# A change to a kernel

A Trainium2 kernel in raw Bass. Each change is traced through the code before it is run; then its result is given, and at the end why.

## The inputs

From the reference program:

~~~python
kernel_name = 'mk_hybrid_d1_jaxref_r8_7b8462'
~~~

The reference program's inputs, by name, type and shape:

~~~text
L0_attn_a_x: float32 [2, 1024, 128]
L0_attn_a_Wq: float32 [128, 1024]
L0_attn_a_Wkv: float32 [128, 128]
L0_attn_a_Wout: float32 [1024, 128]
L0_attn_a_bout: float32 [128]
L0_attn_a_rel_emb: float32 [32, 16]
L0_attn_b_qkv_w: float32 [128, 384]
L0_attn_b_qkv_b: float32 [384]
L0_attn_b_w1_write: float32 [128, 64]
L0_attn_b_w2_write: float32 [128, 64]
L0_attn_b_w1_read: float32 [128, 64]
L0_attn_b_w2_read: float32 [128, 64]
L0_attn_b_kv_geo_w: float32 [128, 256]
L0_attn_b_out_w: float32 [128, 128]
L0_attn_b_out_b: float32 [128]
L0_attn_b_kv_gate: float32 []
L0_attn_b_mem_scale: float32 [16]
L0_attn_b_decay_logits: float32 [16]
L0_ffn_router_w: float32 [128, 8]
L0_ffn_w1: float32 [8, 128, 512]
L0_ffn_b1: float32 [8, 512]
L0_ffn_w2: float32 [8, 512, 128]
L0_ffn_b2: float32 [8, 128]
~~~

## The kernel

This version passes the check below. Parts that the changes do not touch are left out, as marked.

~~~python
import numpy as np
import concourse.bass as bass
from concourse import mybir
from contextlib import ExitStack
F32 = mybir.dt.float32
F32R = mybir.dt.float32r
BF16 = mybir.dt.bfloat16
I32 = mybir.dt.int32
ALU = mybir.AluOpType
ACT = mybir.ActivationFunctionType
AX = mybir.AxisListType
P = 128
BATCH, SEQ, D = 2, 1024, 128
TOK = BATCH * SEQ
TILES = TOK // P
QT = SEQ // P
BANK = 512
BLK = BANK // P
ORDER = (4, 2, 5, 0, 6, 1, 7, 3)
EPS = 1e-5
MASKED = 1e30
A_HEADS, A_DH = 16, 64
BUCKETS, MAX_DIST = 32, 128
BIAS_W = 2 * P
BIAS_M = P + BIAS_W - 1
B_HEADS, B_DH = 16, 8
GRP = 4
REP = P // (GRP * B_DH)
# ... lines 29 to 35 left out
        self.eng, self.sem, self.n = eng, sem, 0
# ... lines 37 to 40 left out
class Phase:
# ... lines 42 to 46 left out
    def sem(self, name):
        sem = self.ctx.enter_context(self.nc.semaphore(f"{self.name}_{name}"))
        self.used.append(sem)
        return sem
    def psum(self, name, shape):
        return self.ctx.enter_context(self.nc.psum_tensor(f"{self.name}_{name}", shape, F32))
    def sb(self, name, shape, dt=F32):
        return self.ctx.enter_context(self.nc.sbuf_tensor(f"{self.name}_{name}", shape, dt))
# ... lines 55 to 58 left out
        for sem in self.used:
            self.nc.sync.sem_clear(sem)
        return out
def layernorm(nc, name, X, xn, xnT, ident, router=None, logit=None, beside=None):
    with Phase(nc, name) as ph:
        stats, mv = ph.sb("stats", [P, TILES, 6]), ph.sb("mv", [P, TILES, 2])
        var, dev, rstd = ph.sb("var", [P, TILES]), ph.sb("dev", [P, TILES]), ph.sb("rstd", [P, TILES])
        bank = [ph.psum(f"bank{i}", [P, BANK]) for i in range(TILES // BLK)]
        chain, var_ready, dev_ready = ph.sem("chain"), ph.sem("var_ready"), ph.sem("dev_ready")
        xn_ready, turned, copied = ph.sem("xn_ready"), ph.sem("turned"), ph.sem("copied")
# ... lines 69 to 72 left out
        def _(dve):
# ... lines 74 to 81 left out
            nc.vector.tensor_scalar(var[:, :], mv[:, :, 1], EPS, None, ALU.add).then_inc(var_ready, 1)
            dve.wait_ge(dev_ready, 1)
            link(nc.vector.reciprocal(rstd[:, :], dev[:, :]))
            for i in range(TILES):
                nc.vector.tensor_scalar(xn[:, i, :], X[:, i, :], mv[:, i, 0:1], rstd[:, i:i + 1],
                                        ALU.subtract, ALU.mult).then_inc(xn_ready, 1)
        @block.scalar
        def _(act):
            act.wait_ge(var_ready, 1)
            nc.scalar.activation(dev[:, :], var[:, :], ACT.Sqrt).then_inc(dev_ready, 1)
            for g in range(TILES // BLK):
                act.wait_ge(turned, g + 1)
                b, at = g // (QT // BLK), 1 + (g % (QT // BLK)) * BANK
                nc.scalar.activation(xnT[:, b, at:at + BANK], bank[g][:, :], ACT.Copy).then_inc(copied, 1)
        @block.tensor
        def _(pe):
            for i in range(TILES):
                pe.wait_ge(xn_ready, i + 1)
                j = i % BLK
                ins = nc.tensor.transpose(bank[i // BLK][:, j * P:(j + 1) * P], xn[:, i, :], ident[:, :])
                if j == BLK - 1:
                    ins.then_inc(turned, 1)
            for i in range(TILES if router is not None else 0):
                if i % BLK == 0:
# ... lines 106 to 126 stand in the diff
    step_no, steps_before = {}, [0]
    for g in range(GROUPS):
        for i in range(steps(g)):
            step_no[g, i] = len(step_no)
        steps_before.append(len(step_no))
    def in_turn(g, j):
        if g == 0 and j == 0:
            yield "q", 0
        if 0 < g <= GROUPS:
# ... lines 136 to 146 stand in the diff
        for kind, key in in_turn(*t):
            slot[kind, key] = len(kinds)
# ... lines 149 to 172 stand in the diff
                return moved_a, step_no[key] + 1
# ... lines 174 to 189 stand in the diff
                at = 1 + tile(g) * P
                for jj in range(BLK):
                    w = (s * BLK + jj) * 2 * A_DH
                    ins = nc.tensor.matmul(dst[:, jj * P:(jj + 1) * P], wq[:, w:w + 2 * A_DH], xnT[:, b, at:at + P],
                                           start=True, stop=True)
                ins.then_inc(slot_filled, 1)
            def scores(g, j):
                b, s = place(g)
                qt, t = tile(g), g * HS + j
# ... lines 199 to 211 stand in the diff
                if i == 0:
                    pe.wait_ge(exp_done, (g + 1) * HS)
                for jj in range(BLK):
                    ins = nc.tensor.transpose(dst[:, jj * P:(jj + 1) * P], probs(g)[:, 2 * jj + half, i * P:(i + 1) * P], ident[:, :])
                ins.then_inc(slot_filled, 1)
            def values(g, i):
                b, s = place(g)
# ... lines 219 to 228 stand in the diff
                dst = open_slot(slot["r", g])
                pe.wait_ge(widened, g + 1)
                for jj in range(BLK):
                    ins = nc.tensor.transpose(dst[:, jj * P:(jj + 1) * P],
                                              wide[g % 2][:, jj * P:(jj + 1) * P], ident[:, :])
                ins.then_inc(slot_filled, 1)
            def project(g):
                b, s = place(g)
                dst = open_slot(slot["y", g])
                pe.wait_ge(scaled, g + 1)
                if g == 0:
                    pe.wait_ge(biased, 1)
                for jj in range(BLK):
                    ins = nc.tensor.matmul(dst[:, 0:P], OT[g % 2][:, jj * P:(jj + 1) * P], woa[:, s * BLK + jj, :],
                                           start=jj == 0, stop=jj == BLK - 1)
                ins.then_inc(slot_filled, 1)
            pe.wait_ge(*loaded)
            for g, j in TICKS:
                if g == 0 and j == 0:
                    queries(0)
                if g < GROUPS:
                    scores(g, j)
                if j == 0 and g >= 2:
                    values(g - 2, steps(g - 2) - 1)
                if 0 < g <= GROUPS:
                    for i in steps_at(g - 1, j):
                        turn(g - 1, i, 0)
# ... lines 256 to 300 stand in the diff
                    dve.wait_ge(widened, g - 1)
                nc.vector.reciprocal(rinv[g % 2][:, :], rowsum[g % 2][:, :]).then_inc(inverted, 1)
            def scale_sums(g):
                dve.wait_ge(summed, steps_before[g + 1])
# ... lines 305 to 311 stand in the diff
                dve.wait_ge(slot_filled, u + 1)
                if g == 0:
                    dve.wait_ge(biased, 1)
# ... lines 315 to 325 stand in the diff
                    scale_sums(g - 2)
                if 0 < g <= GROUPS:
                    for i in steps_at(g - 1, j):
# ... lines 329 to 347 stand in the diff
                act.wait_ge(max_done, t + 1)
                if j == 0 and g >= 2:
                    act.wait_ge(slot_filled, slot["b", (g - 2, steps(g - 2) - 1)] + 1)
                    act.wait_ge(inverted, g - 1)
                nc.scalar.activation(probs(g)[:, j, 0:nk], score[t % 2][:, 0:nk], ACT.Exp, bias=m_all[:, j:j + 1], scale=-1.0,
                                     accum_out=rowsum[g % 2][:, j:j + 1]).then_inc(exp_done, 1)
            def move(g, i):
                k, u = step_no[g, i], slot["a", (g, i)]
# ... lines 356 to 390 stand in the diff
    S_STEPS = tuple((qt, c) for qt in range(QT) for c in range(1 + qt // HALF))
    T_STEPS = tuple((c, kt) for c in range(SEQ // BANK) for kt in range((c + 1) * HALF))
    PER = len(S_STEPS)
    GROUPS = BATCH * NG
    STEPS = GROUPS * PER
    LAG = 10
    VW = V9.shape[-1]
    RING, SLOTS_S = 4, 3
    def half_of(m):
        t = m % PER
        return 0 if t == HALF - 1 else 1 if t == PER - 1 else None
    def ends_chunk(n):
        c, kt = T_STEPS[n % PER]
# ... lines 404 to 421 left out
    slot = {}
# ... lines 423 to 430 left out
    with Phase(nc, name) as ph:
        st = ph.psum("st", [P, GRP, BANK])
        bank = [ph.psum(f"slot{i}", [P, BANK]) for i in range(SLOTS_S)]
        pv = ph.psum("pv", [P, BANK])
        probT = [ph.sb(f"probT{i}", [P, GRP, BANK]) for i in range(2)]
        OT = [ph.sb(f"OT{i}", [P, BANK]) for i in range(2)]
        shift = [ph.sb(f"shift{i}", [P, SEQ], F32R) for i in range(2)]
        least = [ph.sb(f"least{i}", [P, 2, GRP, QT]) for i in range(2)]
        both = ph.sb("both", [P, GRP, HALF])
# ... lines 440 to 445 left out
        st_done, exp_done, masked = ph.sem("st_done"), ph.sem("exp_done"), ph.sem("masked")
        pv_done, out_ready, inverted = ph.sem("pv_done"), ph.sem("out_ready"), ph.sem("inverted")
        block = ph.block()
        def s_part(m):
            qt, c = S_STEPS[m % PER]
# ... lines 451 to 460 left out
        def _(pe):
            def open_slot(u):
                if u >= SLOTS_S:
                    pe.wait_ge(slot_free, u - SLOTS_S + 1)
                return bank[u % SLOTS_S]
            def scores(m, a):
                b, g = place(m)
                qt, c, w = s_part(m)
# ... lines 469 to 479 left out
            def scores_t(n, pair):
                b, g = place(n)
                c, kt, lo = t_part(n)
                if n >= 1:
                    pe.wait_ge(exp_done, 2 * (n - 1) + pair + 1)
# ... lines 485 to 500 left out
            def values(n):
# ... lines 502 to 505 left out
                else:
                    pe.wait_ge(exp_done, 2 * n + 2)
# ... lines 508 to 543 left out
        def _(dve):
            def row_least(m, a):
                qt, c, w = s_part(m)
# ... lines 547 to 550 left out
            def finish_max(m):
                half = half_of(m)
                G = m // PER
                h = halves_before[m]
                dve.wait_ge(slot_free, slot["s", m, GRP - 1] + 1)
                found = least[G % 2][:, 0, :, half * HALF:(half + 1) * HALF]
                if half:
                    nc.vector.tensor_tensor(both[:, :, :], found, least[G % 2][:, 1, :, HALF:], ALU.min).then_inc(joined, 1)
# ... lines 559 to 562 left out
                nc.vector.tensor_scalar(dst[:, :, :, 0].bitcast(F32R), found, -1.0, None, ALU.mult).then_inc(high, 1)
                dve.wait_ge(high, h + 1)
                nc.vector.scalar_tensor_tensor(dst[:, :, :, 1], found, -1.0, dst[:, :, :, 0], ALU.mult, ALU.subtract).then_inc(max_ready, 1)
            def place_shift(k):
                u, half = slot["max", k], half_of(k)
                dve.wait_ge(slot_filled, u + 1)
                if k // PER >= 2:
                    dve.wait_ge(st_done, 2 * ((k // PER - 2) * PER + (HALF if half == 0 else PER)))
# ... lines 571 to 574 left out
            def normalize(k):
# ... lines 576 to 581 left out
                nc.vector.reciprocal(r[:, :, :], got[:, :, :, B_DH]).then_inc(inverted, 1)
# ... lines 583 to 585 left out
                nc.vector.tensor_tensor(dst, got[:, :, :, 0:B_DH], r[:, :, :].unsqueeze(3).to_broadcast([P, HALF, GRP, B_DH]),
                                        ALU.mult).then_inc(slot_free, 1)
# ... lines 588 to 599 left out
        def _(act):
            def exp(n, pair):
# ... lines 602 to 606 left out
                nc.scalar.activation(probT[n % 2][:, two, lo:], st[:, two, lo:], ACT.Exp, scale=-1.0).then_inc(exp_done, 1)
            for n in range(0, STEPS + 1):
# ... lines 609 to 611 left out
                if n >= 1 and ends_chunk(n - 1):
                    i = chunks_before[n - 1]
                    act.wait_ge(pv_done, n)
                    if i >= 2:
                        act.wait_ge(slot_filled, slot["out", chunk_ends[i - 2]] + 1)
                    nc.scalar.activation(OT[i % 2][:, :], pv[:, :], ACT.Copy).then_inc(out_ready, 1)
        @block.gpsimd
        def _(pool):
            def query_alone(j):
                b, g = j // QT // NG, j // QT % NG
                at = b * SEQ + j % QT * P
                if j >= RING:
                    last = max(m for m in range((j - RING) // QT * PER, ((j - RING) // QT + 1) * PER) if tile_of(m) == j - RING)
                    pool.wait_ge(slot_filled, slot["s", last, GRP - 1] + 1)
                nc.gpsimd.tensor_tensor(alone[j % RING][:, :, :], QS4[:, g, at:at + P].bitcast(F32).unsqueeze(1).to_broadcast([P, GRP, P]),
                                        hmask.unsqueeze(2).to_broadcast([P, GRP, P]), ALU.mult).then_inc(q_alone, 1)
            made = 0
            for n in range(-LAG, STEPS):
# ... lines 630 to 633 left out
                if n >= 0 and on_diagonal(n):
                    c, kt, lo = t_part(n)
                    for pair in range(2):
                        pool.wait_ge(exp_done, 2 * n + pair + 1)
# ... lines 638 to 640 left out
def project_out(nc, name, O_all, blocks, w_out, bias, X, ident):
    with Phase(nc, name) as ph:
# ... lines 643 to 646 left out
        moved_act, biased = ph.sem("moved_act"), ph.sem("biased")
# ... lines 648 to 674 left out
        def _(act):
            for i in range(TILES):
                if i >= 2:
                    act.wait_ge(y_done, i - 1)
                for c in range(per):
                    act.wait_ge(turned, i * per + c + 1)
                    w = P * len(part(c))
                    nc.scalar.activation(oT[i % 2][:, c * BLK:c * BLK + len(part(c)), :].rearrange("p j q -> p (j q)"),
                                         pt[(i * per + c) % 4][:, 0:w], ACT.Copy).then_inc(moved_act, 1)
        @block.vector
        def _(dve):
            nc.vector.tensor_tensor(X[:, :, :], X[:, :, :], bias[:, :].unsqueeze(1).to_broadcast([P, TILES, D]),
                                    ALU.add).then_inc(biased, 1)
            dve.wait_ge(biased, 1)
            for i in range(TILES):
                dve.wait_ge(y_done, i + 1)
                nc.vector.tensor_tensor(X[:, i, :], X[:, i, :], y_ps[i % 2][:, 0:D], ALU.add).then_inc(y_used, 1)
def prepare_a(nc, xnT, wkv, KH, KL, Vd, beside):
    with Phase(nc, "prep_a") as ph:
# ... lines 694 to 711 left out
        def _(act):
            for g in range(4):
                act.wait_ge(k_done, g + 1)
                nc.scalar.activation(KH[:, g * BANK:(g + 1) * BANK], kp[g][:, :], ACT.Copy).then_inc(high, 1)
# ... lines 716 to 724 left out
def route(nc, name, logit, consts, slot, gate):
    upper, ones_bf, prio, ebase, spare = consts
    with Phase(nc, name) as ph:
# ... lines 728 to 730 left out
        tot, run, one = ph.sb("tot", [P, TILES, E]), ph.sb("run", [P, TILES, E]), ph.sb("one", [P, TILES])
# ... lines 732 to 750 left out
        def _(dve):
# ... lines 752 to 754 left out
            nc.vector.tensor_tensor(a[:, :, :], logit[:, :, :], wide(m1), ALU.subtract).then_inc(shifted, 1)
# ... lines 756 to 782 left out
def experts(nc, name, xn, X, slot, gate, b1T, b2_dram, w1_dram, w2_dram, xe_dram, ye_dram, ident):
    with Phase(nc, name) as ph:
# ... lines 785 to 901 left out
        def _(act):
            def body(it, last):
                for i in range(NW):
                    n = it * NW + i
                    act.wait_ge(turned, n + 1)
                    nc.scalar.activation(xeT[i][:, :], t_ps[i][:, :], ACT.Copy).then_inc(xeT_ready, 1)
# ... lines 908 to 919 left out
        def _(dve):
            def body(it):
                for i in range(NW):
# ... lines 923 to 931 left out
                    nc.vector.tensor_tensor(ye[i][:, :, :], y_ps[i][:, :, :],
                                            b2[i][:, :].unsqueeze(1).to_broadcast([P, 2, D]), ALU.add).then_inc(ye_ready, 1)
            with dve.Fori(0, ITS) as it:
                body(it)
            for i in range(TILES):
                if i % BLK == 0:
                    dve.wait_ge(fetched[i // BLK], 16 * BLK)
                nc.vector.scalar_tensor_tensor(X[:, i, :], back[:, i, :], gate[:, i:i + 1], X[:, i, :], ALU.mult, ALU.add)
def geometry(nc, xnT, w_geo, sel, decay_logits, scale_row, kv_gate, gate, ident, constants):
    H = B_HEADS
    with Phase(nc, "geo") as ph:
# ... lines 943 to 953 left out
        bank = [ph.psum(f"bank{i}", [P, BANK]) for i in range(7)]
# ... lines 955 to 961 left out
        minus, scaled = ph.sem("minus"), ph.sem("scaled")
# ... lines 963 to 975 left out
        def _(pool):
            constants()
            pool.wait_ge(g_moved, TILES // 2)
            for c, (i, j) in enumerate(LINE):
                nc.gpsimd.tensor_tensor(T[:, c, :, :], pt(0, j), pt(1, i), ALU.mult).then_inc(minus, 1)
            pool.wait_ge(scaled, 1)
# ... lines 982 to 984 left out
        def _(pe):
# ... lines 986 to 1006 left out
            for i in range(TILES):
                if i % BLK == 0:
                    pe.wait_ge(used, len(order) * (i // QT + 1) // BATCH - (1 - i % QT // BLK))
# ... lines 1010 to 1014 left out
        def _(act):
            nc.scalar.activation(dec_e[0:ROWS, :], decay_logits[0:ROWS, :], ACT.Exp, scale=-1.0).then_inc(dec_exp, 1)
            for i in range(TILES // 2):
                act.wait_ge(g_done, i + 1)
                nc.scalar.activation(G[:, 2 * i:2 * i + 2, :, :, :].rearrange("p t a h c -> p (t a h c)"), bank[i % 7][:, :],
                                     ACT.Copy).then_inc(g_moved, 1)
            act.wait_ge(nz, 1)
            nc.scalar.activation(e1[:, :, :], z[:, :, :], ACT.Exp, scale=-1.0).then_inc(ez, 1)
        @block.vector
        def _(dve):
# ... lines 1025 to 1047 left out
            dve.sem_inc(scaled, 1)
# ... lines 1049 to 1051 left out
            for b in range(BATCH):
                for g in range(3):
                    n = (b * 3 + g) * 4
                    m = M[g % 2]
                    for c in range(2):
                        dve.wait_ge(turned, n + c + 1)
                        nc.vector.tensor_tensor_scan(m[:, 1 + c * BANK:1 + (c + 1) * BANK], decay_b[:, 0:BANK],
                                                     bank[(n + c) % 7][0:ROWS, :],
                                                     0.0 if c == 0 else m[:, c * BANK:c * BANK + 1],
                                                     ALU.mult, ALU.add).then_inc(used, 1)
# ... lines 1062 to 1070 left out
            nc.vector.tensor_tensor(z[:, :, :], s_ps[:, :, :], scale_row[:, :].unsqueeze(1).to_broadcast([P, TILES, H]),
                                    ALU.mult).then_inc(nz, 1)
# ... lines 1073 to 1076 left out
def prepare_b(nc, xnT, w_kv, kv_bias, w_q, q_bias, gate, QS4, KS4, V9, hi_sign, lo_q, lo_k, ident):
    H = B_HEADS
    NG = H // GRP
    with Phase(nc, "prep_b") as ph:
# ... lines 1081 to 1094 left out
        def _(pe):
# ... lines 1096 to 1103 left out
            for i in range(TILES):
# ... lines 1105 to 1107 left out
                nc.tensor.matmul(kv_ps[i % 2][:, :], xnT[:, b, at:at + P], w_kv[:, :], start=True, stop=True).then_inc(kv_done, 1)
# ... lines 1109 to 1118 left out
        def _(act):
            def high_keys(i):
                act.wait_ge(k_done, i + 1)
                nc.scalar.activation(KS4[:, :, i * P:(i + 1) * P], k_ps[i % 2][:, :].rearrange("p (g t) -> p g t", g=NG),
                                     ACT.Copy, scale=hi_sign[:, 1:2]).then_inc(k_high, 1)
            act.wait_ge(shifted, 1)
            for i in range(TILES):
# ... lines 1126 to 1129 left out
                nc.scalar.activation(q[i % 4][:, :], q_ps[i % 2][:, :], ACT.Identity, bias=q_shift[:, g:g + 1],
                                     scale=-(B_DH ** -0.5)).then_inc(q_copied, 1)
                act.wait_ge(q_copied, i + 1)
                nc.scalar.activation(QS4[:, g, t * BANK:(t + 1) * BANK], q[i % 4][:, :], ACT.Copy, scale=hi_sign[:, 0:1]).then_inc(q_high, 1)
# ... lines 1134 to 1138 left out
        def _(dve):
            nc.vector.tensor_scalar(q_shift[:, :], q_bias[:, :], -(B_DH ** -0.5), None, ALU.mult).then_inc(shifted, 1)
            def repeat(i):
# ... lines 1142 to 1144 left out
                nc.vector.tensor_copy(rep[i % 2][:, :, :, :, :].rearrange("p g a r d -> p (g a) r d"),
                                      kv[:, i, 0, :, :].unsqueeze(2).to_broadcast([P, H, REP, B_DH])).then_inc(rep_done, 1)
            def low(i):
# ... lines 1148 to 1150 left out
                nc.vector.scalar_tensor_tensor(dst, q[i % 4][:, :], lo_q, dst.bitcast(F32), ALU.mult, ALU.add).then_inc(q_low, 1)
                dve.wait_ge(k_high, i + 1)
                dst = KS4[:, :, i * P:(i + 1) * P]
                nc.vector.scalar_tensor_tensor(dst, k_ps[i % 2][:, :].rearrange("p (g t) -> p g t", g=NG), lo_k,
                                               dst.bitcast(F32), ALU.mult, ALU.add).then_inc(k_free, 1)
            for i in range(TILES):
                dve.wait_ge(kv_done, i + 1)
                nc.vector.tensor_tensor(kv[:, i, :, :, :].rearrange("p a h d -> p (a h d)"), kv_ps[i % 2][:, :],
                                        kv_bias[:, :], ALU.add).then_inc(kv_read, 1)
# ... lines 1160 to 1167 left out
        def _(pool):
            link = Chain(pool, pool_chain)
            nc.gpsimd.memset(V9[:, :, :, B_DH:], 1.0)
            for i in range(TILES):
# ... lines 1172 to 1176 left out
                nc.gpsimd.tensor_tensor(kv[:, i, 0, :, :], kv[:, i, 0, :, :], kv[:, i, 2, :, :], ALU.add).then_inc(keyed, 1)
                nc.gpsimd.tensor_tensor(V9[:, i, :, 0:B_DH], kv[:, i, 1, :, :], kv[:, i, 3, :, :], ALU.add)
COLS, at = {}, 0
for key, width in (("ident", P), ("upper", P), ("ones", P), ("window", P), ("prio", TILES * E), ("ebase", TILES * E),
                   ("spare", TILES), ("sel", 3 * B_HEADS), ("hmask", GRP), ("sign", 2), ("low", 2), ("bucket", BIAS_M)):
# ... lines 1182 to 1184 left out
def tables():
# ... lines 1186 to 1210 left out
    for m in range(BIAS_M):
# ... lines 1212 to 1215 left out
        half = BUCKETS // 2
# ... lines 1217 to 1223 left out
def build(nc, t, out):
    ctx = ExitStack()
    with ctx:
        def sb(name, shape, dt=F32):
            return ctx.enter_context(nc.sbuf_tensor(name, shape, dt))
        def dram(name, shape):
            return nc.dram_tensor(name, shape, F32, kind="Internal")
        X, xn, xnT = sb("X", [P, TILES, D]), sb("xn", [P, TILES, D]), sb("xnT", [P, BATCH, SEQ + 1])
        tab = sb("tab", [P, TABLE_W])
        col = {k: tab[:, lo:hi] for k, (lo, hi) in COLS.items()}
        ident = col["ident"]
        upper_bf, ones_bf = sb("upper_bf", [P, P], BF16), sb("ones_bf", [P, P], BF16)
        wkv = sb("wkv", [P, 2, 2, A_DH])
        woa, bouta = sb("woa", [P, A_HEADS * A_DH // P, D]), sb("bouta", [P, D])
        router, b1T = sb("router", [P, E]), sb("b1T", [P, FB, E])
        w_geo, qkvw, geow = sb("w_geo", [P, 4, 4 * B_HEADS]), sb("qkvw", [P, 3 * D]), sb("geow", [P, 2 * D])
        w_kv, w_q = sb("w_kv", [P, BANK]), sb("w_q", [P, B_HEADS // GRP, P])
        kv_bias, q_bias = sb("kv_bias", [P, BANK]), sb("q_bias", [P, B_HEADS // GRP])
        wob, boutb = sb("wob", [P, 1, D]), sb("boutb", [P, D])
        kv_gate, scale_row, decay = sb("kv_gate", [P, 1]), sb("scale_row", [P, B_HEADS]), sb("decay", [P, 1])
        slot, gate = sb("slot", [P, TILES], I32), sb("gate", [P, TILES])
        bias_dram = dram("bias_by_query_and_key", [A_HEADS * P, BIAS_W])
        by_dist_dram, xe_dram, ye_dram = dram("bias_by_distance", [B_HEADS, BIAS_M]), dram("to_experts", [SLOTS + TOK, D]), dram("from_experts", [SLOTS + TOK, D])
        def row(a, n, offset=0):
            return bass.AP(tensor=a.tensor, offset=offset, ap=[[0, P], [1, n]])
        attn = ExitStack()
# ... lines 1250 to 1256 stand in the diff
        loaded, g_done, g_ready, zeroed = (ph.sem(n) for n in ("loaded", "g_done", "g_ready", "zeroed"))
        g_stored, zfill, late, small = (ph.sem(n) for n in ("g_stored", "zfill", "late", "small"))
        tables_ready, biased, cleared = ph.sem("tables_ready"), ph.sem("biased"), ph.sem("cleared")
        expanded = [ph.sem(f"expanded{i}") for i in range(2)]
        first = ExitStack()
        LATE = 10 + 4
        g_ps = first.enter_context(nc.psum_tensor("g", [P, BANK], F32))
        block = first.enter_context(nc.Block())
        @block.sync
        def _(sp):
            sp.dma_start(X[:, :, :], t["x"].rearrange("b (t p) d -> p (b t) d", p=P)).then_inc(loaded, 16)
            sp.dma_start(tab[:, :], t["table"]).then_inc(loaded, 16)
            sp.dma_start(rel[0:BUCKETS, :], t["rel_emb"]).then_inc(loaded, 16)
            for i in range(2):
                sp.dma_start(wkv[:, i, :, :], bass.AP(tensor=t["Wkv"].tensor, offset=i * A_DH, ap=[[2 * A_DH, P], [0, 2], [1, A_DH]])
                             ).then_inc(loaded, 16)
            sp.wait_ge(loaded, 16 * 5)
        @block.tensor
        def _(pe):
            pe.wait_ge(loaded, 16 * 5)
            pe.wait_ge(zeroed, 1)
            lo, hi = COLS["bucket"]
            nc.tensor.matmul(g_ps[0:A_HEADS, 0:BIAS_M], rel[:, :], tab[0:BUCKETS + 1, lo:hi], start=True, stop=True).then_inc(g_done, 1)
# ... lines 1280 to 1285 stand in the diff
            nc.vector.tensor_copy(upper_bf[:, :], col["upper"])
            nc.vector.tensor_copy(ones_bf[:, :], col["ones"])
        first.close()
        def fills(block):
            @block.sync
            def _(sp):
                sp.wait_ge(g_ready, 1)
                sp.dma_start(by_dist_dram[:, :], g_sb[:, :]).then_inc(g_stored, 16)
                sp.wait_ge(g_stored, 16)
                sp.dma_start(wqa[:, :], t["Wq"]).then_inc(tables_ready, 16)
                for i in range(2):
                    heads = slice(i * A_HEADS // 2, (i + 1) * A_HEADS // 2)
                    sp.dma_start(bias_dram[:, :].rearrange("(h p) w -> h p w", p=P)[heads],
                                 bass.AP(tensor=by_dist_dram, offset=heads.start * BIAS_M + P - 1,
                                         ap=[[BIAS_M, A_HEADS // 2], [-1, P], [1, BIAS_W]])).then_inc(expanded[i], 16)
        def bias_stored(block):
            @block.sync
            def _(sp):
# ... lines 1304 to 1310 stand in the diff
                     (kv_bias[:, 0:2 * D], row(t["qkv_b"], 2 * D, D)), (wob[:, 0, :], t["out_w"]), (boutb[:, :], row(t["out_b"], D)),
                     (kv_gate[:, :], bass.AP(tensor=t["kv_gate"].tensor, offset=0, ap=[[0, P], [1, 1]])),
                     (scale_row[:, :], row(t["mem_scale"], B_HEADS))]
                    + [(w_geo[:, i, :], t[k]) for i, k in enumerate(("w1_write", "w1_read", "w2_write", "w2_read"))]
                ):
                    sp.dma_start(dst, src).then_inc(late, 16)
        def last_loads(block):
            @block.sync
            def _(sp):
                for h in range(ROWS // B_HEADS):
                    sp.dma_start(decay[h * B_HEADS:(h + 1) * B_HEADS, :], t["decay_logits"].rearrange("(h a) -> h a", a=1)).then_inc(small, 16)
                for a in range(GRP):
                    for r in range(REP):
                        sp.dma_start(q_bias[a * 32 + r * B_DH:a * 32 + (r + 1) * B_DH, :],
                                      bass.AP(tensor=t["qkv_b"].tensor, offset=a * B_DH, ap=[[1, B_DH], [GRP * B_DH, B_HEADS // GRP]]), allow_slow_non_contiguous=True
                                      ).then_inc(small, 16)
                for f in range(FB):
                    sp.dma_start(b1T[:, f, :], t["b1"][:, f * P:(f + 1) * P].rearrange("e p -> p e"), allow_slow_non_contiguous=True).then_inc(small, 16)
                sp.wait_ge(cleared, 1)
                sp.dma_start(bass.AP(tensor=xe_dram, offset=0, ap=[[D, P], [P * D, TILES], [1, D]]), xn[:, :, :]).then_inc(zfill, 16)
                sp.dma_start(bass.AP(tensor=ye_dram, offset=SLOTS * D, ap=[[D, P], [P * D, TILES], [1, D]]), xn[:, :, :]).then_inc(zfill, 16)
                sp.wait_ge(zfill, 32)
                sp.wait_ge(late, 16 * LATE)
                sp.wait_ge(small, 16 * (ROWS // B_HEADS + GRP * REP + FB))
            @block.gpsimd
            def _(pool):
                nc.gpsimd.memset(xn[:, :, :], 0.0).then_inc(cleared, 1)
# ... lines 1338 to 1347 stand in the diff
            with nc.psum_tensor(name + "_logit", [P, BANK // E, E], F32) as banked:
                logit = banked[:, 0:TILES, :]
                layernorm(nc, name + "_ln", X, xn, xnT, ident, router, logit)
                route(nc, name + "_route", logit,
                      (upper_bf, ones_bf) + tuple(col[k].rearrange("p (t e) -> p t e", t=TILES) for k in ("prio", "ebase"))
# ... lines 1353 to 1359 stand in the diff
            gate_b = a.enter_context(nc.sbuf_tensor("gate_b", [P, TILES, B_HEADS], F32))
            ones_r = a.enter_context(nc.sbuf_tensor("ones_r", [P, P], F32R))
            ident_bf, later_bf = (a.enter_context(nc.sbuf_tensor(n, [P, P], BF16)) for n in ("ident_bf", "later_bf"))
            cols = [a.enter_context(nc.sbuf_tensor(f"cols{i}", [P, QT, P], F32)) for i in range(2)]
            def constants():
                nc.gpsimd.tensor_copy(ones_r[:, :], col["ones"])
                nc.gpsimd.tensor_copy(ident_bf[:, :], ident[:, :])
                nc.gpsimd.tensor_copy(later_bf[:, :], col["window"])
                for c in cols:
                    nc.gpsimd.memset(c[:, :, :], 0.0)
            geometry(nc, xnT, w_geo[:, :, :].rearrange("p a b -> p (a b)"), col["sel"].rearrange("p (g h) -> p g h", g=3),
                     decay, scale_row, kv_gate, gate_b, ident, constants)
            QS4, KS4 = (a.enter_context(nc.sbuf_tensor(n, [P, B_HEADS // GRP, TOK], F32R)) for n in ("QS4", "KS4"))
            V9 = a.enter_context(nc.sbuf_tensor("V9", [P, TILES, B_HEADS, 32], F32))
            O = a.enter_context(nc.sbuf_tensor("Ob", [P, TILES, D], F32))
            lo = COLS["low"][0]
            prepare_b(nc, xnT, w_kv, kv_bias, w_q, q_bias, gate_b, QS4, KS4, V9, col["sign"],
                      tab[:, lo:lo + 1], tab[:, lo + 1:lo + 2], ident)
            attention_b(nc, "attn_b", QS4, KS4, V9, O, ident, col["hmask"], ones_r, ident_bf, later_bf, cols)
            project_out(nc, "out_b", O, 1, wob, boutb, X, ident)
        moe("moe2")
        with Phase(nc, "store") as ph:
# ... lines 1382 to 1384 left out
            def _(sp):
                sp.dma_start(out.rearrange("b (t p) d -> p (b t) d", p=P), X[:, :, :]).then_inc(stored, 16)
                sp.wait_ge(stored, 16)
def kernel(**inputs):
# ... lines 1389 to 1392 left out
    for name, a in list(inputs.items()) + [("table", tables())]:
        a = np.ascontiguousarray(a).reshape(np.shape(a) or (1,))
        key = f"in_{name}_dram"
# ... lines 1396 to 1404 left out
~~~

## The check

Each version is built for the chip and then run in the instruction-level simulator with its race detector on. The run must end, and the outputs must be finite and agree with the reference within bounds. A version can fail by a data race, a semaphore race, a deadlock, NaN or inf, wrong values, a read of memory that it has not written, or a refusal by the build. The simulator fills memory that was never written with NaN and refuses most reads of bytes that still belong to an earlier tile.

## Change 1, to the kernel above

~~~diff
--- before.py
+++ after.py
@@ -106,21 +106,25 @@
                     pe.wait_ge(copied, i // BLK + 1)
                 at = 1 + (i % QT) * P
                 nc.tensor.matmul(logit[:, i, :], xnT[:, i // QT, at:at + P], router[:, :], start=True, stop=True)
-def attention_a(nc, name, xnT, wq, KH, KL, Vd, bias_near, woa, X, ident, loaded, biased, beside):
+def attention_a(nc, name, xnT, wq, KH, KL, Vd, bias_near, woa, X, ident, loaded, biased, copies, beside):
     HS = 8
     SETS = BATCH * A_HEADS // HS
     GROUPS = SETS * QT
     UNITS = GROUPS * HS
-    RING = 3
+    RING, SLOTS_S = 3, 3
+    QAT, RAT, YAT = 2, 5, 3
     scale = -(A_DH ** -0.5)
     OWN = [slice(0, A_DH), slice(A_DH, P)]
     def tile(g):
-        return ORDER[g % QT]
+        return g % QT
     def steps(g):
         return tile(g) + 1
     def place(g):
         n = g // QT
         return n // 2, n % 2
+    def near_cols(g):
+        n = P * steps(g)
+        return n - BANK if n - BANK >= BIAS_W else min(n, BIAS_W)
     def steps_at(g, j):
         return [i for i in range(steps(g)) if 1 + i * (HS - 1) // steps(g) == j]
     TICKS = [(g, j) for g in range(GROUPS + 1) for j in range(HS)] + [(GROUPS + 1, j) for j in range(4)]
@@ -136,11 +140,11 @@
             for i in steps_at(g - 1, j):
                 yield "a", (g - 1, i)
                 yield "b", (g - 1, i)
-            if j == 2:
+            if j == RAT:
                 yield "r", g - 1
-        if 2 <= g and j == 3:
+        if 2 <= g and j == YAT:
             yield "y", g - 2
-        if g + 1 < GROUPS and j == 5:
+        if g + 1 < GROUPS and j == QAT:
             yield "q", g + 1
     slot, kinds = {}, []
     for t in TICKS:
@@ -149,24 +153,25 @@
             kinds.append((kind, key))
     with Phase(nc, name) as ph:
         score = [ph.psum(f"score{i}", [P, 2 * BANK]) for i in range(2)]
-        bank = [ph.psum(f"slot{i}", [P, BANK]) for i in range(2)]
-        o_ps = [ph.psum(f"o{i}", [P, BANK]) for i in range(2)]
+        bank = [ph.psum(f"slot{i}", [P, BANK]) for i in range(SLOTS_S)]
+        o_ps = ph.psum("o", [P, BANK])
         QS = [[ph.sb(f"QS{i}{c}", [P, BLK, P], F32R) for c in "ab"] for i in range(2)]
-        prob = [ph.sb("prob_long", [P, HS, SEQ]), ph.sb("prob_short", [P, HS, BANK])]
+        raw = [ph.sb(f"raw{i}", [P, BANK]) for i in range(2)]
+        prob = [ph.sb(f"prob{i}", [P, HS, SEQ]) for i in range(2)]
         pts = [[ph.sb(f"pts{c}{i}", [P, BANK]) for i in range(RING)] for c in "ab"]
         R = [ph.sb(f"R{i}", [P, BANK]) for i in range(2)]
         OT = [ph.sb(f"OT{i}", [P, BANK]) for i in range(2)]
         wide = [ph.sb(f"wide{i}", [P, BANK]) for i in range(2)]
         m_far, m_all = ph.sb("m_far", [P, HS]), ph.sb("m_all", [P, HS])
         rowsum, rinv = [ph.sb(f"rowsum{i}", [P, HS]) for i in range(2)], [ph.sb(f"rinv{i}", [P, HS]) for i in range(2)]
-        qk_done, far_done, max_done, exp_done = (ph.sem(n) for n in ("qk_done", "far_done", "max_done", "exp_done"))
+        first_done, qk_done, far_done, max_done, exp_done = (ph.sem(n) for n in ("first_done", "qk_done", "far_done", "max_done", "exp_done"))
         slot_filled, moved_a, moved_b = ph.sem("slot_filled"), ph.sem("moved_a"), ph.sem("moved_b")
-        high_done, queries_ready = ph.sem("high_done"), ph.sem("queries_ready")
+        copied, high_done, queries_ready = ph.sem("copied"), ph.sem("high_done"), ph.sem("queries_ready")
         inverted, widened, spread = (ph.sem(n) for n in ("inverted", "widened", "spread"))
         summed, scaled, added = (ph.sem(n) for n in ("summed", "scaled", "added"))
         block = ph.block()
         def probs(g):
-            return prob[0 if tile(g) >= BLK else 1]
+            return prob[g % 2]
         def emptied(u):
             kind, key = kinds[u]
             if kind == "a":
@@ -174,16 +179,16 @@
             if kind == "b":
                 return moved_b, step_no[key] + 1
             if kind == "q":
-                return queries_ready, key + 1
+                return copied, key + 1
             if kind == "r":
                 return spread, key + 1
             return added, key + 1
         @block.tensor
         def _(pe):
             def open_slot(u):
-                if u >= 2:
-                    pe.wait_ge(*emptied(u - 2))
-                return bank[u % 2]
+                if u >= SLOTS_S:
+                    pe.wait_ge(*emptied(u - SLOTS_S))
+                return bank[u % SLOTS_S]
             def queries(g):
                 b, s = place(g)
                 dst = open_slot(slot["q", g])
@@ -199,13 +204,15 @@
                 if t >= 2:
                     pe.wait_ge(exp_done, t - 1)
                 if j == 0:
-                    pe.wait_ge(queries_ready, g + 1)
+                    pe.wait_ge(queries_ready, 2 * (g + 1))
                 for c0 in range(0, P * (qt + 1), BANK):
                     w = max(min(BANK, P * (qt + 1) - c0), 2 * P)
                     at = b * SEQ + c0
                     for k, part in enumerate((KH, KL)):
                         ins = nc.tensor.matmul(score[t % 2][:, c0:c0 + w], QS[g % 2][j % 2][:, j // 2, :],
                                                part[:, at:at + w], start=k == 0, stop=k == 1)
+                    if k == 1 and c0 + BANK < P * (qt + 1):
+                        ins.then_inc(first_done, 1)
                 ins.then_inc(qk_done, 1)
             def turn(g, i, half):
                 dst = open_slot(slot["ab"[half], (g, i)])
@@ -219,10 +226,10 @@
                 k = step_no[g, i]
                 pe.wait_ge(moved_a, k + 1)
                 pe.wait_ge(moved_b, k + 1)
-                if i == 0 and g >= 2:
-                    pe.wait_ge(scaled, g - 1)
+                if i == 0 and g >= 1:
+                    pe.wait_ge(scaled, g)
                 for half in range(2):
-                    ins = nc.tensor.matmul(o_ps[g % 2][OWN[half], :], Vd[:, b * QT + i, OWN[half]], pts[half][k % RING][:, :],
+                    ins = nc.tensor.matmul(o_ps[OWN[half], :], Vd[:, b * QT + i, OWN[half]], pts[half][k % RING][:, :],
                                            start=i == 0, stop=i == steps(g) - 1, tile_position=(0, half * A_DH))
                 ins.then_inc(summed, 1)
             def spread_inverse(g):
@@ -256,45 +263,38 @@
                         turn(g - 1, i, 1)
                         if i > 0:
                             values(g - 1, i - 1)
-                    if j == 2:
+                    if j == RAT:
                         spread_inverse(g - 1)
-                if g >= 2 and j == 3:
+                if g >= 2 and j == YAT:
                     project(g - 2)
-                if g + 1 < GROUPS and j == 5:
+                if g + 1 < GROUPS and j == QAT:
                     queries(g + 1)
         @block.vector
         def _(dve):
-            far_no = {t: i for i, t in enumerate(t for t in range(UNITS) if P * steps(t // HS) > BIAS_W)}
-            def low_queries(g):
-                u = slot["q", g]
-                dve.wait_ge(high_done, g + 1)
-                for half in range(2):
-                    own, other = OWN[half], OWN[1 - half]
-                    q = QS[g % 2][half].rearrange("p j q -> p (j q)")
-                    ins = nc.vector.scalar_tensor_tensor(q[other, :], bank[u % 2][own, :], scale, q[own, :].bitcast(F32),
-                                                         ALU.mult, ALU.subtract)
-                ins.then_inc(queries_ready, 1)
+            far_no = {t: i for i, t in enumerate(t for t in range(UNITS) if near_cols(t // HS) < P * steps(t // HS))}
+            two_no = {t: i for i, t in enumerate(t for t in range(UNITS) if P * steps(t // HS) > BANK)}
             def row_max(g, j):
                 b, s = place(g)
                 t, nk = g * HS + j, P * steps(g)
-                win = min(nk, BIAS_W)
+                win = near_cols(g)
                 least = 3e38
                 if t >= HS:
                     dve.wait_ge(exp_done, t - HS + 1)
-                dve.wait_ge(qk_done, t + 1)
+                dve.wait_ge(*((first_done, two_no[t] + 1) if nk - win == BANK else (qk_done, t + 1)))
                 if nk > win:
                     least = m_far[:, j:j + 1]
                     nc.vector.tensor_reduce(least, score[t % 2][:, 0:nk - win], AX.X, ALU.min).then_inc(far_done, 1)
                     dve.wait_ge(far_done, far_no[t] + 1)
+                    dve.wait_ge(qk_done, t + 1)
                 near = score[t % 2][:, nk - win:nk]
-                nc.vector.tensor_tensor_reduce(out=near, in0=near, in1=bias_near[:, s * HS + j, BIAS_W - win:], scale=1.0, scalar=least,
+                nc.vector.tensor_tensor_reduce(out=near, in0=near, in1=bias_near[:, s * HS + j, BANK - win:], scale=1.0, scalar=least,
                                                op0=ALU.add, op1=ALU.min, accum_out=m_all[:, j:j + 1]).then_inc(max_done, 1)
             def move(g, i):
                 k, u = step_no[g, i], slot["b", (g, i)]
                 dve.wait_ge(slot_filled, u + 1)
                 if k >= RING:
                     dve.wait_ge(summed, k - RING + 1)
-                nc.vector.tensor_copy(pts[1][k % RING][:, :], bank[u % 2][:, :]).then_inc(moved_b, 1)
+                nc.vector.tensor_copy(pts[1][k % RING][:, :], bank[u % SLOTS_S][:, :]).then_inc(moved_b, 1)
             def invert(g):
                 dve.wait_ge(exp_done, (g + 1) * HS)
                 if g >= 2:
@@ -305,7 +305,7 @@
                 dve.wait_ge(spread, g + 1)
                 if g >= 2:
                     dve.wait_ge(slot_filled, slot["y", g - 2] + 1)
-                nc.vector.tensor_tensor(OT[g % 2][:, :], o_ps[g % 2][:, :], R[g % 2][:, :], ALU.mult).then_inc(scaled, 1)
+                nc.vector.tensor_tensor(OT[g % 2][:, :], o_ps[:, :], R[g % 2][:, :], ALU.mult).then_inc(scaled, 1)
             def add(g):
                 b, s = place(g)
                 u = slot["y", g]
@@ -315,11 +315,9 @@
                 if s:
                     dve.wait_ge(added, g - QT + 1)
                 x = X[:, b * QT + tile(g), :]
-                nc.vector.tensor_tensor(x, x, bank[u % 2][:, 0:P], ALU.add).then_inc(added, 1)
+                nc.vector.tensor_tensor(x, x, bank[u % SLOTS_S][:, 0:P], ALU.add).then_inc(added, 1)
             dve.wait_ge(*loaded)
             for g, j in TICKS:
-                if g == 0 and j == 0:
-                    low_queries(0)
                 if g < GROUPS:
                     row_max(g, j)
                 if j == 0 and g >= 2:
@@ -329,19 +327,22 @@
                         move(g - 1, i)
                     if j == 1:
                         invert(g - 1)
-                if g >= 2 and j == 3:
+                if g >= 2 and j == YAT:
                     add(g - 2)
-                if g + 1 < GROUPS and j == 5:
-                    low_queries(g + 1)
         @block.scalar
         def _(act):
-            def high_queries(g):
+            def copy_queries(g):
                 u = slot["q", g]
                 act.wait_ge(slot_filled, u + 1)
-                for half in range(2):
-                    ins = nc.scalar.activation(QS[g % 2][half].rearrange("p j q -> p (j q)")[OWN[half], :], bank[u % 2][OWN[half], :],
-                                               ACT.Copy, scale=scale)
-                ins.then_inc(high_done, 1)
+                if g >= 2:
+                    act.wait_ge(queries_ready, 2 * (g - 1))
+                nc.scalar.activation(raw[g % 2][:, :], bank[u % SLOTS_S][:, :], ACT.Copy, scale=scale).then_inc(copied, 1)
+            def high_queries(g, half):
+                own = OWN[half]
+                act.wait_ge(copied, g + 1)
+                if g >= 2:
+                    act.wait_ge(qk_done, (g - 1) * HS)
+                nc.scalar.activation(QS[g % 2][half].rearrange("p j q -> p (j q)")[own, :], raw[g % 2][own, :], ACT.Copy).then_inc(high_done, 1)
             def exp(t):
                 g, j = t // HS, t % HS
                 nk = P * steps(g)
@@ -356,35 +357,57 @@
                 act.wait_ge(slot_filled, u + 1)
                 if k >= RING:
                     act.wait_ge(summed, k - RING + 1)
-                nc.scalar.activation(pts[0][k % RING][:, :], bank[u % 2][:, :], ACT.Copy).then_inc(moved_a, 1)
+                nc.scalar.activation(pts[0][k % RING][:, :], bank[u % SLOTS_S][:, :], ACT.Copy).then_inc(moved_a, 1)
             def spread_rows(g):
                 u = slot["r", g]
                 act.wait_ge(slot_filled, u + 1)
                 if g >= 2:
                     act.wait_ge(scaled, g - 1)
-                nc.scalar.activation(R[g % 2][:, :], bank[u % 2][:, :], ACT.Copy).then_inc(spread, 1)
+                nc.scalar.activation(R[g % 2][:, :], bank[u % SLOTS_S][:, :], ACT.Copy).then_inc(spread, 1)
             for g, j in TICKS:
                 t = g * HS + j
                 if g == 0 and j == 0:
-                    high_queries(0)
+                    copy_queries(0)
+                    for half in range(2):
+                        high_queries(0, half)
                 if 0 < t <= UNITS:
                     exp(t - 1)
                 if 0 < g <= GROUPS:
                     for i in steps_at(g - 1, j):
                         move(g - 1, i)
-                    if j == 2:
+                    if j == RAT:
                         spread_rows(g - 1)
-                if g + 1 < GROUPS and j == 5:
-                    high_queries(g + 1)
+                if g + 1 < GROUPS and j == QAT:
+                    copy_queries(g + 1)
+                for half in range(2):
+                    if g + 1 < GROUPS and j == QAT + 1 + half:
+                        high_queries(g + 1, half)
         beside(block)
         @block.gpsimd
         def _(pool):
-            for g in range(GROUPS):
+            def split_queries(g):
+                for half in range(2):
+                    pool.wait_ge(high_done, 2 * g + half + 1)
+                    q, own, other = QS[g % 2][half].rearrange("p j q -> p (j q)"), OWN[half], OWN[1 - half]
+                    if g + half:
+                        pool.wait_ge(queries_ready, 2 * g + half)
+                    nc.gpsimd.tensor_tensor(q[other, :], raw[g % 2][own, :], q[own, :].bitcast(F32), ALU.subtract).then_inc(queries_ready, 1)
+            def widen(g):
                 pool.wait_ge(inverted, g + 1)
+                pool.wait_ge(queries_ready, 2 * min(g + 2, GROUPS))
                 if g >= 2:
                     pool.wait_ge(slot_filled, slot["r", g - 2] + 1)
                 nc.gpsimd.tensor_copy(wide[g % 2][:, :].rearrange("p (h d) -> p h d", h=HS),
                                       rinv[g % 2][:, :].unsqueeze(2).to_broadcast([P, HS, A_DH])).then_inc(widened, 1)
+            for n, sem in copies:
+                pool.wait_ge(sem, n)
+            split_queries(0)
+            split_queries(1)
+            for g in range(GROUPS):
+                widen(g)
+                if g + 2 < GROUPS:
+                    pool.wait_ge(widened, g + 1)
+                    split_queries(g + 2)
 def attention_b(nc, name, QS4, KS4, V9, O_all, ident, hmask, ones_r, ident_bf, later_bf, cols):
     NG = B_HEADS // GRP
     HALF = BANK // P
@@ -1250,7 +1273,7 @@
         KH, KL = (attn.enter_context(nc.sbuf_tensor(n, [P, TOK], F32R)) for n in ("KH", "KL"))
         Vd = attn.enter_context(nc.sbuf_tensor("Vd", [P, TILES, P], F32))
         wqa = attn.enter_context(nc.sbuf_tensor("wqa", [P, A_HEADS * A_DH], F32))
-        bias_near = attn.enter_context(nc.sbuf_tensor("bias_near", [P, A_HEADS, BIAS_W], F32))
+        bias_near = attn.enter_context(nc.sbuf_tensor("bias_near", [P, A_HEADS, BANK], F32))
         ph = attn.enter_context(Phase(nc, "setup"))
         rel = ph.sb("rel", [BUCKETS + 1, A_HEADS])
         g_sb = ph.sb("g_sb", [A_HEADS, BIAS_M])
@@ -1280,6 +1303,7 @@
         @block.vector
         def _(dve):
             nc.vector.memset(rel[BUCKETS:BUCKETS + 1, :], 1.0).then_inc(zeroed, 1)
+            nc.vector.memset(bias_near[:, :, 0:BANK - BIAS_W], 0.0)
             nc.vector.memset(kv_bias[:, 2 * D:], 0.0)
             dve.wait_ge(g_done, 1)
             nc.vector.tensor_copy(g_sb[:, :], g_ps[0:A_HEADS, 0:BIAS_M]).then_inc(g_ready, 1)
@@ -1304,7 +1328,7 @@
                 for i in range(2):
                     heads = slice(i * A_HEADS // 2, (i + 1) * A_HEADS // 2)
                     sp.wait_ge(expanded[i], 16)
-                    sp.dma_start(bias_near[:, heads, :], bias_dram[:, :].rearrange("(h p) w -> p h w", p=P)[:, heads, :]).then_inc(tables_ready, 16)
+                    sp.dma_start(bias_near[:, heads, BANK - BIAS_W:], bias_dram[:, :].rearrange("(h p) w -> p h w", p=P)[:, heads, :]).then_inc(tables_ready, 16)
                 for dst, src in (
                     [(woa[:, :, :], t["Wout"].rearrange("(j p) d -> p j d", p=P)), (bouta[:, :], row(t["bout"], D)),
                      (router[:, :], t["router_w"]), (qkvw[:, :], t["qkv_w"]), (geow[:, :], t["kv_geo_w"]),
@@ -1338,10 +1362,10 @@
                 pool.wait_ge(late, 16 * LATE)
                 nc.gpsimd.tensor_tensor(X[:, :, :], X[:, :, :], bouta[:, :].unsqueeze(1).to_broadcast([P, TILES, D]),
                                         ALU.add).then_inc(biased, 1)
-                nc.gpsimd.tensor_copy(w_kv[:, 0:2 * D], qkvw[:, D:])
-                nc.gpsimd.tensor_copy(w_kv[:, 2 * D:], geow[:, :])
+                nc.gpsimd.tensor_copy(w_kv[:, 0:2 * D], qkvw[:, D:]).then_inc(cleared, 1)
+                nc.gpsimd.tensor_copy(w_kv[:, 2 * D:], geow[:, :]).then_inc(cleared, 1)
                 nc.gpsimd.tensor_copy(w_q[:, :, :].rearrange("p g (a r d) -> p (g a) r d", a=GRP, r=REP),
-                                      qkvw[:, 0:D].rearrange("p (h d) -> p h d", h=B_HEADS).unsqueeze(2).to_broadcast([P, B_HEADS, REP, B_DH]))
+                                      qkvw[:, 0:D].rearrange("p (h d) -> p h d", h=B_HEADS).unsqueeze(2).to_broadcast([P, B_HEADS, REP, B_DH])).then_inc(cleared, 1)
         layernorm(nc, "a_ln", X, xn, xnT, ident, beside=fills)
         prepare_a(nc, xnT, wkv[:, :, :, :].rearrange("p a b d -> p a (b d)"), KH, KL, Vd, bias_stored)
         def moe(name):
@@ -1353,7 +1377,7 @@
                       + (col["spare"],), slot, gate)
             experts(nc, name + "_experts", xn, X, slot, gate, b1T, t["b2"], t["w1"], t["w2"], xe_dram, ye_dram, ident)
         with attn:
-            attention_a(nc, "attn_a", xnT, wqa, KH, KL, Vd, bias_near, woa, X, ident, (tables_ready, 16 * 3), biased, last_loads)
+            attention_a(nc, "attn_a", xnT, wqa, KH, KL, Vd, bias_near, woa, X, ident, (tables_ready, 16 * 3), biased, [(1, biased), (4, cleared)], last_loads)
         moe("moe1")
         layernorm(nc, "b_ln", X, xn, xnT, ident)
         with ExitStack() as a:
~~~

### Trace

1. Hunks in order.
- Signature gains `copies`. RING stays 3, `SLOTS_S` is 3, and QAT/RAT/YAT are 2/5/3. `tile` becomes natural order, and `near_cols` is new.
- `in_turn`: "r" moves to j==5 and "q" to j==2.
- Buffers: three slot banks, one `o_ps`, `raw` x2, two full-length `prob`. New semaphores are `first_done` and `copied`.
- `emptied`/`open_slot`: depth 3, with "q" released by `copied`.
- PE: `queries_ready` is counted in twos, `first_done` is added, and `values` waits `scaled >= g`.
- DVE: `low_queries` is removed, and `row_max` has a wider near window and an early wait.
- ACT: copy and high are split over ticks. Pool: `split_queries` joins `widen`.
- `bias_near` is 512 wide, with a memset and a shifted DMA. `cleared` rises to 4.

2. PSUM: score takes 2 x 2 banks, the slots 3 and `o` 1, so 8 of 8. `g_ps` is closed earlier by `first.close()`, and the logit tensor is opened only after `with attn`. It fits.

3. SBUF growth is large: prob +16384, raw +4096, bias_near +16384. In bytes:
- X, xn and xnT are 24584. The table is 967 - 256 + 32E words, which is 4892 at E=8; E and FB are left out.
- The bf16 tables are 512, wkv 1024, woa+bouta 4608, router+b1T 4E+4·FB·E.
- w_geo, qkvw and geow are 3584, w_kv+w_q 4096, the biases 2064, wob+boutb 1024, small ones 200.
- With E=8, FB=4 that is about 46748.
- attn: KH+KL 16384, Vd 8192, wqa 4096, bias_near 32768, rel+g_sb 1596, in all 63036.
- The phase: QS 8192, raw 4096, prob 65536, pts 12288, R+OT+wide 12288, row scalars 192, in all 102592.
- The total is 212376 against about 212,800. The margin is about 400 bytes, and rounding to 32 bytes costs about 100. It fits for E=8, but E=16 would not. The deciding constants are left out, so this remains a risk and not a finding.

4. Are the near windows right? `near_cols` for steps 1..8 gives 128, 256, 256, 256, 256, 256, 384, 512. The far width is 0, 0, 128, 256, 384, 512, 512, 512. The bias slice `BANK - win:` has width win each time, and its last 256 columns are the DMA'd table. Columns 0..255 are zero from `nc.vector.memset(bias_near[:, :, 0:BANK - BIAS_W], 0.0)`, so the extra near columns get the same zero bias that far columns had. The values agree.

5. Does `first_done` count match? It rises when `c0 + BANK < P * (qt + 1)`, once for steps 5..8, which is what `two_no` selects. With a far width of 512 the DVE reads only bank 0 of score while PE writes bank 1, so the banks differ. `dve.wait_ge(qk_done, t + 1)` precedes the near read. For steps 5 the far width is 384, so `qk_done` is waited at once. `far_no` uses `near_cols < nk`, the same test as `nk > win`.

6. Does slot order match PE order? A tick gives a/b pairs, r, y, q; PE does turns, spread, project, queries. Start: q0 is u0, q1 at (0,2) is u1, a(0,0) is u2, and b(0,0) is u3 waiting `copied >= 1`. A middle trip with steps 8 puts turns at j = 1,1,2,3,4,5,6,7. At j=1 the second pair waits for moves that ACT and DVE issue after work PE has already issued. The last trip, (GROUPS+1,3), projects GROUPS-1.

7. Can single `o_ps` be overwritten early or lock up? `values(g,0)` waits `scaled >= g`, so `scale_sums(g-1)` is complete. DVE issues that at tick (g+1,0), needing `spread >= g` from ACT at (g,5) and the last values from PE at (g+1,0). `values(g,0)` comes at (g+1,1) or later, or at (g+2,0) for one step. The cycle does not close on itself. The start flags clear only each half's own quadrants.

8. Query pipeline hazards. `copy_queries(g)` overwrites raw[g%2] after `queries_ready >= 2(g-1)`, which means splits through g-2 are finished. `high_queries(g)` waits `qk_done >= (g-1)*HS`, so PE has finished with QS of g-2. The Pool's write of the other half follows `high_done >= 2g+half+1`, and so follows that wait. PE needs `2 * (g + 1)`, both halves. For g=2: copy at (1,2) waits 2, highs come at (1,3) and (1,4), and scores start at (2,0) after 6.

9. Does Pool deadlock? Its order is split 0, split 1, widen 0, split 2, widen 1, and so on. Split 1 needs highs at (0,3),(0,4), and `widen(0)` needs `inverted >= 1` from DVE (1,1). PE needs `widened` at (1,5), before it needs split 2 at (2,0). The end waits for `2 * GROUPS`, which all splits supply. The initial waits, `biased` 1 and `cleared` 4, come from earlier Pool instructions, fed by `late` DMAs issued in prep_a.

10. Pool operands: `raw` and QS are SBUF, so the PSUM ban is respected. The output starts 64 partitions from its inputs. The Trainium skill warns that consecutive Pool instructions do not order the cores; here `queries_ready` and `widened` waits stand between dependent or alternating instructions. It does not explicitly say whether an elementwise Pool output may start on other partitions than its inputs, so a small risk stays. The arithmetic, scaled minus rounded high, is what DVE did before.

11. `cleared` now reaches 4 while sync waits for 1. The first increment is the xn memset's, ahead of the others on Pool, and instruction completion joins all cores. The copies wait `late` first. The order holds for the zero-fill DMA.

12. Reuse of prob, rowsum, R, wide. exp(g,0) waits slot b(g-2,last) and `inverted >= g-1`; prob was already split by parity, since the old order alternated. R waits `scaled >= g-1`, and wide waits r(g-2). `add` with s=1 waits `added >= g-QT+1`, and natural order keeps the same X tile eight groups apart. All are covered.

13. The setup memset of `bias_near` sits on DVE, whose block is closed before the layernorm. Its reader is also DVE, blocks later, and the DMA touches disjoint columns.

14. Weighing: no ordering or counting fault was found. The leading danger is the SBUF total near 208 KiB, then the partition-shifted Pool subtraction. The riskiest new access is PE refilling the one `o_ps` bank, closed by `pe.wait_ge(scaled, g)`. The forecast is a pass.

Verdict before the run: it passes the check (chance of passing: 77 in 100).

### Result

The version passed the check.

## Why change 1 passed

A near version failed with a data race:

~~~text
RaceCondition: Serialization hazard (Pool instruction with Q7 core 4 writing SBUF partitions 64-79 then Pool instruction with Q7 core 0 writing SBUF partitions 64-79): the earlier instruction is Pool instruction #10 and engine Pool is only synchronized with Pool instructions through #4 when the current instruction issues; two Q7 cores both reading, or both writing, the same 16 SBUF partitions at the same time can corrupt data and hang the Pool engine (seen on trn2 hardware). Make the Pool engine wait for the earlier instruction's completion before it issues the current one.
Earlier instruction:
[cut]
~~~

From that version to this one (the hunks that bear on the fault; 2 others are left out):

~~~diff
--- before.py
+++ after.py
@@ -107,5 +107,5 @@
                 at = 1 + (i % QT) * P
                 nc.tensor.matmul(logit[:, i, :], xnT[:, i // QT, at:at + P], router[:, :], start=True, stop=True)
-def attention_a(nc, name, xnT, wq, KH, KL, Vd, bias_near, woa, X, ident, loaded, biased, beside):
+def attention_a(nc, name, xnT, wq, KH, KL, Vd, bias_near, woa, X, ident, loaded, biased, copies, beside):
     HS = 8
     SETS = BATCH * A_HEADS // HS
@@ -390,19 +390,23 @@
                     pool.wait_ge(high_done, 2 * g + half + 1)
                     q, own, other = QS[g % 2][half].rearrange("p j q -> p (j q)"), OWN[half], OWN[1 - half]
-                    ins = nc.gpsimd.tensor_tensor(q[other, :], raw[g % 2][own, :], q[own, :].bitcast(F32), ALU.subtract)
-                ins.then_inc(queries_ready, 1)
+                    if g + half:
+                        pool.wait_ge(queries_ready, 2 * g + half)
+                    nc.gpsimd.tensor_tensor(q[other, :], raw[g % 2][own, :], q[own, :].bitcast(F32), ALU.subtract).then_inc(queries_ready, 1)
             def widen(g):
                 pool.wait_ge(inverted, g + 1)
+                pool.wait_ge(queries_ready, 2 * min(g + 2, GROUPS))
                 if g >= 2:
                     pool.wait_ge(slot_filled, slot["r", g - 2] + 1)
                 nc.gpsimd.tensor_copy(wide[g % 2][:, :].rearrange("p (h d) -> p h d", h=HS),
                                       rinv[g % 2][:, :].unsqueeze(2).to_broadcast([P, HS, A_DH])).then_inc(widened, 1)
+            for n, sem in copies:
+                pool.wait_ge(sem, n)
             split_queries(0)
-            for g in range(1, GROUPS + 1):
-                if g > 1:
-                    widen(g - 2)
-                if g < GROUPS:
-                    split_queries(g)
-            widen(GROUPS - 1)
+            split_queries(1)
+            for g in range(GROUPS):
+                widen(g)
+                if g + 2 < GROUPS:
+                    pool.wait_ge(widened, g + 1)
+                    split_queries(g + 2)
 def attention_b(nc, name, QS4, KS4, V9, O_all, ident, hmask, ones_r, ident_bf, later_bf, cols):
     NG = B_HEADS // GRP
@@ -1359,8 +1363,8 @@
                 nc.gpsimd.tensor_tensor(X[:, :, :], X[:, :, :], bouta[:, :].unsqueeze(1).to_broadcast([P, TILES, D]),
                                         ALU.add).then_inc(biased, 1)
-                nc.gpsimd.tensor_copy(w_kv[:, 0:2 * D], qkvw[:, D:])
-                nc.gpsimd.tensor_copy(w_kv[:, 2 * D:], geow[:, :])
+                nc.gpsimd.tensor_copy(w_kv[:, 0:2 * D], qkvw[:, D:]).then_inc(cleared, 1)
+                nc.gpsimd.tensor_copy(w_kv[:, 2 * D:], geow[:, :]).then_inc(cleared, 1)
                 nc.gpsimd.tensor_copy(w_q[:, :, :].rearrange("p g (a r d) -> p (g a) r d", a=GRP, r=REP),
-                                      qkvw[:, 0:D].rearrange("p (h d) -> p h d", h=B_HEADS).unsqueeze(2).to_broadcast([P, B_HEADS, REP, B_DH]))
+                                      qkvw[:, 0:D].rearrange("p (h d) -> p h d", h=B_HEADS).unsqueeze(2).to_broadcast([P, B_HEADS, REP, B_DH])).then_inc(cleared, 1)
         layernorm(nc, "a_ln", X, xn, xnT, ident, beside=fills)
         prepare_a(nc, xnT, wkv[:, :, :, :].rearrange("p a b d -> p a (b d)"), KH, KL, Vd, bias_stored)
@@ -1374,5 +1378,5 @@
             experts(nc, name + "_experts", xn, X, slot, gate, b1T, t["b2"], t["w1"], t["w2"], xe_dram, ye_dram, ident)
         with attn:
-            attention_a(nc, "attn_a", xnT, wqa, KH, KL, Vd, bias_near, woa, X, ident, (tables_ready, 16 * 3), biased, last_loads)
+            attention_a(nc, "attn_a", xnT, wqa, KH, KL, Vd, bias_near, woa, X, ident, (tables_ready, 16 * 3), biased, [(1, biased), (4, cleared)], last_loads)
         moe("moe1")
         layernorm(nc, "b_ln", X, xn, xnT, ident)
~~~

The riskiest place is the Pool's move between instructions that start at partition 0 and ones that start at 64. For half 0, `nc.gpsimd.tensor_tensor(q[other, :], ...)` writes from partition 64, so Q7 core 0 writes partitions 64-79. A 128-partition Pool write gives those partitions to core 4. This start-relative counting is a settled fact; the message supplies the rule that two cores may not both write, or both read, the same 16 partitions.

`for n, sem in copies: pool.wait_ge(sem, n)`, with `[(1, biased), (4, cleared)]`, keeps the full-width setup writes before `split_queries(0)`. The 4 is the memset plus three copies. `pool.wait_ge(widened, g + 1)` protects each split that follows a widen, and `pool.wait_ge(queries_ready, 2 * min(g + 2, GROUPS))` each widen; half 1 also reads from 64.

The near version had no such waits, its w_kv and w_q copies raised nothing, and Pool was synchronised only through #4. The message's core 4 then core 0 on partitions 64-79 fits a full-width write followed by a half 0 split. The pair is likely the last setup copy, into `w_q`, and the first split; the message does not name it. Half 0 to half 1 gives no such clash: both use cores 0-3, on disjoint reads and disjoint writes.

The trace in hindsight. Step 10 decided it, but only in part. It says `queries_ready` and `widened` waits stand between the instructions, under the rule for stale reads. It misses the clash of cores on shared partitions and the full-width setup copies before `split_queries(0)`. Step 9 meets the `biased` and `cleared` waits only as a deadlock question.

Step 3 is false in "967 - 256 + 32E words": the printed widths sum to 967 + 32E, and 1223 words at E=8 give its 4892 bytes. Its total of 212376 rests on guessed E and FB, which are left out. The pass settles that the build found space and accepted the Pool output starting 64 partitions from its inputs. It shows nothing about that shift on a chip (not run).

To carry over. When Pool work on a 64-partition operand starting at 64 is added beside full-width Pool work, count the Q7 cores from each operand's start. Check for a completion wait at every switch, including the first one after Pool instructions that a helper put in the same block.
